# Attention score-bank rotation, and router matmul order with an unrolled threshold search

A Trainium2 kernel in raw Bass, reviewed for correctness before it was run.

## The reference

~~~python
import numpy as np
import jax
import jax.numpy as jnp
def _softmax(x, axis=-1):
    return jax.nn.softmax(x, axis=axis)
def _gelu(x):
    return jax.nn.gelu(x, approximate=True)
def _silu(x):
    return jax.nn.silu(x)
def _sigmoid(x):
    return jax.nn.sigmoid(x)
def _layernorm(x, axis=-1, eps=1e-05):
    m = jnp.mean(x, axis=axis, keepdims=True)
    v = jnp.var(x, axis=axis, keepdims=True)
    return (x - m) / jnp.sqrt(v + eps)
def _scatter_add(tgt, idx, src, axis=0):
    return tgt.at[idx].add(src)
def _segment_sum(src, seg, n):
    return jax.ops.segment_sum(src, seg, n)
kernel_name = 'mk_macaron_d2_jaxref_r4_fb6e44'
def setup_inputs(seed: int=0):
    np.random.seed(seed)
    _w = jnp.asarray
    def _L0_attn_setup():
        import jax, jax.numpy as jnp
        import numpy as np
        N_HEAD = 16
        L_PARAM = 2
        def _build_sets(T, Lp):
            sets = []
            L = 2 ** Lp
            while L <= T:
                for i in range(T // L):
                    sets.append((i * L, (i + 1) * L - 1))
                L *= 2
            return np.asarray(sets, dtype=np.int32)
        def _get_slice(x_cum, l_idx, r_idx):
            r = x_cum[:, :, r_idx, :]
            l = x_cum[:, :, l_idx - 1, :] * (l_idx >= 1)[None, None, :, None]
            return r - l
        key = jax.random.key(seed)
        k1, k2, k3 = jax.random.split(key, 3)
        B, T, C = (2, 512, 256)
        x = jax.random.normal(k1, (B, T, C), dtype=jnp.float32)
        W_attn = jax.random.normal(k2, (3 * C, C), dtype=jnp.float32) * 0.02
        W_proj = jax.random.normal(k3, (C, C), dtype=jnp.float32) * 0.02
        return {'x': x, 'W_attn': W_attn, 'W_proj': W_proj}
    _L0_attn_in = _L0_attn_setup()
    def _L0_ffn_setup():
        import jax, jax.numpy as jnp
        import numpy as np
        INT4_QMAX = 7.0
        def simulate_quantize_int4(w):
            scale = jnp.max(jnp.abs(w)) / INT4_QMAX
            q = jnp.clip(jnp.round(w / scale), -8.0, 7.0)
            return q * scale
        key = jax.random.key(seed)
        k_x, k_w, k_bias, k_a, k_b = jax.random.split(key, 5)
        d_in, features, rank = (256, 256, 16)
        x = jax.random.normal(k_x, (4, 2048, d_in), dtype=jnp.float32)
        kernel = jax.random.normal(k_w, (d_in, features), dtype=jnp.float32)
        bias = jax.random.normal(k_bias, (features,), dtype=jnp.float32)
        a = jax.random.normal(k_a, (d_in, rank), dtype=jnp.float32) * (1.0 / np.sqrt(d_in))
        b = jax.random.normal(k_b, (rank, features), dtype=jnp.float32) * 0.01
        return {'x': x, 'kernel': kernel, 'bias': bias, 'a': a, 'b': b}
    _L0_ffn_in = _L0_ffn_setup()
    def _L1_attn_setup():
        import jax, jax.numpy as jnp
        import numpy as np
        DIM = 256
        B, N = (8, 1024)
        EPS = 1e-06
        key = jax.random.key(seed)
        k1, k2, k3, k4 = jax.random.split(key, 4)
        x = jax.random.normal(k1, (B, N, DIM), dtype=jnp.float32)
        s = 1.0 / np.sqrt(DIM)
        W_qkv = jax.random.uniform(k2, (3 * DIM, DIM), jnp.float32, -s, s)
        W_out = jax.random.uniform(k3, (DIM, DIM), jnp.float32, -s, s)
        b_out = jax.random.uniform(k4, (DIM,), jnp.float32, -s, s)
        return {'x': x, 'W_qkv': W_qkv, 'W_out': W_out, 'b_out': b_out}
    _L1_attn_in = _L1_attn_setup()
    def _L1_ffn_setup():
        import jax, jax.numpy as jnp
        import numpy as np
        E, G, TOPK = (32, 16, 2)
        HID, INTER, A_INTER = (256, 512, 128)
        CAP_FACTOR = 1.25
        SCALE = 0.05
        def _stats(x):
            mean = x.mean(-1, keepdims=True)
            std = jnp.std(x, axis=-1, keepdims=True, ddof=1)
            mn = x.min(-1, keepdims=True)
            mx = x.max(-1, keepdims=True)
            l2 = jnp.linalg.norm(x, axis=-1, keepdims=True)
            sp = (jnp.abs(x) < 1e-06).astype(x.dtype).mean(-1, keepdims=True)
            return jnp.concatenate([mean, std, mn, mx, l2, sp], -1)
        key = jax.random.key(seed)
        ks = jax.random.split(key, 8)
        B, N = (4, 256)
        s = lambda k, shape, sc: jax.random.normal(k, shape, jnp.float32) * sc
        return {'x': jax.random.normal(ks[0], (B, N, HID), jnp.float32), 'r1_w': s(ks[1], (HID // 2, HID + 6), 0.02), 'r1_b': jnp.zeros((HID // 2,), jnp.float32), 'r2_w': s(ks[2], (E, HID // 2), 0.02), 'w_up': s(ks[3], (E, 2 * INTER, HID), 0.02), 'w_down': s(ks[4], (E, HID, INTER), 0.02), 'a_up': s(ks[5], (G, 2 * A_INTER, HID), 0.02), 'a_down': s(ks[6], (G, HID, A_INTER), 0.02)}
    _L1_ffn_in = _L1_ffn_setup()
    _d = {'L0_attn_x': _L0_attn_in['x'], 'L0_attn_W_attn': _L0_attn_in['W_attn'], 'L0_attn_W_proj': _L0_attn_in['W_proj'], 'L0_ffn_kernel': _L0_ffn_in['kernel'], 'L0_ffn_bias': _L0_ffn_in['bias'], 'L0_ffn_a': _L0_ffn_in['a'], 'L0_ffn_b': _L0_ffn_in['b'], 'L1_attn_W_qkv': _L1_attn_in['W_qkv'], 'L1_attn_W_out': _L1_attn_in['W_out'], 'L1_attn_b_out': _L1_attn_in['b_out'], 'L1_ffn_r1_w': _L1_ffn_in['r1_w'], 'L1_ffn_r1_b': _L1_ffn_in['r1_b'], 'L1_ffn_r2_w': _L1_ffn_in['r2_w'], 'L1_ffn_w_up': _L1_ffn_in['w_up'], 'L1_ffn_w_down': _L1_ffn_in['w_down'], 'L1_ffn_a_up': _L1_ffn_in['a_up'], 'L1_ffn_a_down': _L1_ffn_in['a_down']}
    _x0 = _d['L0_attn_x']
    _d['L0_attn_x'] = jax.random.normal(jax.random.fold_in(jax.random.key(seed), 1), (4, 1024, 256), dtype=_x0.dtype)
    del _x0
    return _d
def reference(L0_attn_x, L0_attn_W_attn, L0_attn_W_proj, L0_ffn_kernel, L0_ffn_bias, L0_ffn_a, L0_ffn_b, L1_attn_W_qkv, L1_attn_W_out, L1_attn_b_out, L1_ffn_r1_w, L1_ffn_r1_b, L1_ffn_r2_w, L1_ffn_w_up, L1_ffn_w_down, L1_ffn_a_up, L1_ffn_a_down):
    def _L0_attn_ref(x, W_attn, W_proj):
        import jax, jax.numpy as jnp
        import numpy as np
        N_HEAD = 16
        L_PARAM = 2
        def _build_sets(T, Lp):
            sets = []
            L = 2 ** Lp
            while L <= T:
                for i in range(T // L):
                    sets.append((i * L, (i + 1) * L - 1))
                L *= 2
            return np.asarray(sets, dtype=np.int32)
        def _get_slice(x_cum, l_idx, r_idx):
            r = x_cum[:, :, r_idx, :]
            l = x_cum[:, :, l_idx - 1, :] * (l_idx >= 1)[None, None, :, None]
            return r - l
        B, T, C = x.shape
        nh, hs = (N_HEAD, C // N_HEAD)
        scale = 1.0 / np.sqrt(hs).astype(np.float32)
        qkv = x @ W_attn.T
        q, k, v = jnp.split(qkv, 3, axis=2)
        q = q.reshape(B, T, nh, hs).transpose(0, 2, 1, 3)
        k = k.reshape(B, T, nh, hs).transpose(0, 2, 1, 3)
        v = v.reshape(B, T, nh, hs).transpose(0, 2, 1, 3)
        k_cum = jnp.cumsum(k, axis=2)
        v_cum = jnp.cumsum(v, axis=2)
        sets = _build_sets(T, L_PARAM)
        l_idx = jnp.asarray(sets[:, 0])
        r_idx = jnp.asarray(sets[:, 1])
        K = _get_slice(k_cum, l_idx, r_idx)
        V = _get_slice(v_cum, l_idx, r_idx)
        t = jnp.arange(T)
        mask = t[:, None] >= r_idx[None, :]
        att_logits = jnp.einsum('bhtd,bhsd->bhts', q, K) * scale
        att_logits = jnp.where(mask[None, None], att_logits, -jnp.inf)
        Lmin = 2 ** L_PARAM
        tail_len = t % Lmin + 1
        l_tail = t - tail_len + 1
        K_tail = _get_slice(k_cum, l_tail, t)
        V_tail = _get_slice(v_cum, l_tail, t)
        att_tail = jnp.sum(q * K_tail, axis=-1) * scale
        logits = jnp.concatenate([att_logits, att_tail[..., None]], axis=-1)
        att = jax.nn.softmax(logits, axis=-1)
        out = jnp.einsum('bhts,bhsd->bhtd', att[..., :-1], V) + att[..., -1:] * V_tail
        out = out.transpose(0, 2, 1, 3).reshape(B, T, C)
        return out @ W_proj.T
    def _L0_ffn_ref(x, kernel, bias, a, b):
        import jax, jax.numpy as jnp
        import numpy as np
        INT4_QMAX = 7.0
        def simulate_quantize_int4(w):
            scale = jnp.max(jnp.abs(w)) / INT4_QMAX
            q = jnp.clip(jnp.round(w / scale), -8.0, 7.0)
            return q * scale
        w = simulate_quantize_int4(kernel)
        y = jnp.einsum('bsd,df->bsf', x, w) + bias
        lora = jnp.einsum('bsr,rf->bsf', jnp.einsum('bsd,dr->bsr', x, a), b)
        return y + lora
    def _L1_attn_ref(x, W_qkv, W_out, b_out):
        import jax, jax.numpy as jnp
        import numpy as np
        DIM = 256
        B, N = (8, 1024)
        EPS = 1e-06
        qkv = jnp.einsum('bnd,ed->bne', x, W_qkv)
        q, k, v = jnp.split(qkv, 3, axis=-1)
        q = jax.nn.relu(q) + EPS
        k = jax.nn.relu(k) + EPS
        kv = jnp.einsum('bnd,bne->bde', k, v)
        z = 1.0 / (jnp.einsum('bnd,bd->bn', q, k.sum(axis=1)) + EPS)
        attn = jnp.einsum('bnd,bde,bn->bne', q, kv, z)
        return jnp.einsum('bne,fe->bnf', attn, W_out) + b_out
    def _L1_ffn_ref(x, r1_w, r1_b, r2_w, w_up, w_down, a_up, a_down):
        import jax, jax.numpy as jnp
        import numpy as np
        E, G, TOPK = (32, 16, 2)
        HID, INTER, A_INTER = (256, 512, 128)
        CAP_FACTOR = 1.25
        SCALE = 0.05
        def _stats(x):
            mean = x.mean(-1, keepdims=True)
            std = jnp.std(x, axis=-1, keepdims=True, ddof=1)
            mn = x.min(-1, keepdims=True)
            mx = x.max(-1, keepdims=True)
            l2 = jnp.linalg.norm(x, axis=-1, keepdims=True)
            sp = (jnp.abs(x) < 1e-06).astype(x.dtype).mean(-1, keepdims=True)
            return jnp.concatenate([mean, std, mn, mx, l2, sp], -1)
        B, N, C = x.shape
        xf = x.reshape(-1, C)
        T = xf.shape[0]
        cap = int(CAP_FACTOR * T / E)
        ri = jnp.concatenate([xf, _stats(xf)], -1)
        h = jax.nn.gelu(ri @ r1_w.T + r1_b, approximate=False)
        probs = jax.nn.softmax(h @ r2_w.T, -1)
        topp, topi = jax.lax.top_k(probs, TOPK)
        wnorm = topp / topp.sum(-1, keepdims=True)
        eids = jnp.arange(E)
        hit = topi[..., None] == eids
        routed = hit.any(1)
        Wc = jnp.where(hit, wnorm[..., None], 0.0).sum(1)
        score = jnp.where(routed, probs, -jnp.inf)
        idx = jnp.argsort(-score, axis=0)[:cap].T
        valid = jnp.take_along_axis(routed.T, idx, 1)
        w = jnp.take_along_axis(Wc.T, idx, 1) * valid
        xe = xf[idx]
        up = jnp.einsum('eci,eji->ecj', xe, w_up)
        gate, upv = jnp.split(up, 2, axis=-1)
        hact = jax.nn.silu(gate) * upv
        ye = jnp.einsum('ecj,eoj->eco', hact, w_down)
        out = jnp.zeros((T, C), xf.dtype).at[idx.reshape(-1)].add((w[..., None] * ye).reshape(-1, C))
        Wmask = jnp.zeros((T, E), xf.dtype).at[idx, eids[:, None]].add(w)
        gw = SCALE * Wmask.reshape(T, G, E // G).sum(-1)
        aup = jnp.einsum('tc,gjc->tgj', xf, a_up)
        ag, av = jnp.split(aup, 2, axis=-1)
        ah = jax.nn.silu(ag) * av
        ay = jnp.einsum('tgj,goj->tgo', ah, a_down)
        out = out + jnp.einsum('tg,tgo->to', gw, ay)
        return out.reshape(B, N, C)
    x = L0_attn_x
    x = x + 0.5 * _L0_ffn_ref(_layernorm(x, axis=-1), L0_ffn_kernel, L0_ffn_bias, L0_ffn_a, L0_ffn_b)
    x = x + _L0_attn_ref(_layernorm(x, axis=-1), L0_attn_W_attn, L0_attn_W_proj)
    x = x + 0.5 * _L0_ffn_ref(_layernorm(x, axis=-1), L0_ffn_kernel, L0_ffn_bias, L0_ffn_a, L0_ffn_b)
    x = x + 0.5 * _L1_ffn_ref(_layernorm(x, axis=-1), L1_ffn_r1_w, L1_ffn_r1_b, L1_ffn_r2_w, L1_ffn_w_up, L1_ffn_w_down, L1_ffn_a_up, L1_ffn_a_down)
    x = x + _L1_attn_ref(_layernorm(x, axis=-1), L1_attn_W_qkv, L1_attn_W_out, L1_attn_b_out)
    x = x + 0.5 * _L1_ffn_ref(_layernorm(x, axis=-1), L1_ffn_r1_w, L1_ffn_r1_b, L1_ffn_r2_w, L1_ffn_w_up, L1_ffn_w_down, L1_ffn_a_up, L1_ffn_a_down)
    return x
_drawn_inputs = setup_inputs
def setup_inputs(seed=0):
    import zlib
    import numpy as np
    out = dict(_drawn_inputs(seed))
    spreads = {'L1_ffn_r1_b': (0.0, 0.8)}
    factors = {'L0_ffn_a': 8.0,
     'L0_ffn_b': 8.0,
     'L1_attn_W_qkv': 8.0,
     'L1_attn_W_out': 8.0,
     'L1_attn_b_out': 8.0,
     'L1_ffn_r1_w': 8.0,
     'L1_ffn_r2_w': 8.0,
     'L1_ffn_w_up': 8.0,
     'L1_ffn_w_down': 8.0,
     'L1_ffn_a_up': 8.0,
     'L1_ffn_a_down': 8.0}
    for name, (base, spread) in spreads.items():
        noise = np.random.default_rng([zlib.crc32(name.encode()), seed]).standard_normal(out[name].shape)
        drawn = base * np.exp(spread * noise) if base else spread * noise
        out[name] = jnp.asarray(drawn.astype(out[name].dtype))
    for name, factor in factors.items():
        out[name] = (out[name] * factor).astype(out[name].dtype)
    return out
~~~

## The kernel before

This version passed the check below.

Parts that the change does not touch are left out, as marked.

~~~python
from contextlib import ExitStack
import concourse.bass as bass
from concourse import mybir
ALU = mybir.AluOpType
ACT = mybir.ActivationFunctionType
F32 = mybir.dt.float32
BF16 = mybir.dt.bfloat16
I32 = mybir.dt.int32
AX_X = mybir.AxisListType.X
RMAX = bass.bass_isa.ReduceOp.max
P = 128
BATCH, SEQ, C = 4, 1024, 256
TOKENS = BATCH * SEQ
TILES = TOKENS // P
CC = C // P
GT = 4
GROUP = GT * P
GROUPS = TILES // GT
LN_EPS = 1e-5
class Shared:
    pass
class Stage:
    def __init__(self, nc, name):
        self.nc, self.name, self.ctx, self.sems = nc, name, ExitStack(), []
    def sb(self, name, shape, dt=F32):
        return self.ctx.enter_context(self.nc.sbuf_tensor(f"{self.name}_{name}", shape, dt))
    def sem(self, name):
        self.sems.append(self.nc.alloc_semaphore(name=f"{self.name}_{name}"))
# ... lines 29 to 33 left out
class Chain:
    def __init__(self, eng, sem):
        self.eng, self.sem, self.base, self.n = eng, sem, 0, 0
    def link(self, ins):
        ins.then_inc(self.sem, 1)
        self.n += 1
        self.eng.wait_ge(self.sem, self.base + self.n)
    def enter(self, turn, per):
        self.outer, self.per = self.base + self.n, per
        self.base, self.n = turn * per + self.outer, 0
# ... lines 44 to 46 left out
def setup(nc, s, w_dram, b_dram, a_dram, lora_b_dram, x_dram):
    st = Stage(nc, "setup")
    sb, sem = st.sb, st.sem
    RANK = a_dram.shape[0]
# ... lines 51 to 64 left out
    with nc.Block(no_gpsimd_drain=True) as block:
# ... lines 66 to 74 left out
        def _(pool):
# ... lines 76 to 78 left out
            nc.gpsimd.affine_select(out=s.ident[:], in_=s.ident[:], compare_op=ALU.not_equal, fill=1.0,
                                    base=0, pattern=[[-1, P]], channel_multiplier=1).then_inc(ident_made, 1)
            pool.wait_ge(amax_made, 1)
            nc.gpsimd.partition_all_reduce(amax[:, 1:2], amax[:, 0:1], P, RMAX).then_inc(amax_all, 1)
# ... lines 83 to 115 left out
def tile_stats(nc, s, tile0):
    for k in range(GT):
        ins = nc.vector.bn_stats(s.stats[:, tile0 + k, :], s.x[:, tile0 + k, :])
    return ins
def mean_and_var(nc, chain, stats, mean, var, tmp):
    m0, m1, v0, v1 = (stats[:, :, i] for i in (1, 4, 2, 5))
    nc.vector.tensor_tensor(mean, m0, m1, ALU.add)
# ... lines 123 to 143 left out
def ffn(nc, s, name):
# ... lines 145 to 150 left out
    TURNS = GROUPS // 2
    with nc.Block(no_gpsimd_drain=True) as block:
# ... lines 153 to 187 left out
        def _(pe):
            def turn(g, b, first=False):
                pe.wait_ge(normed, g + 1)
                if not first:
                    pe.wait_ge(copied, g - 1)
                transpose_group(nc, s, 2 * b, xn[:, b]).then_inc(turned, 1)
            def multiply(g, b, first=False):
                pe.wait_ge(copied, g + 1)
                if not first:
# ... lines 197 to 216 left out
        def _(act):
            def copy(g, b, first=False):
                act.wait_ge(turned, g + 1)
                if not first:
# ... lines 221 to 228 left out
def alloc_shared(nc, s):
    s.x = nc.alloc_sbuf_tensor("x_res", [P, TILES, C], F32)
    s.stats = nc.alloc_sbuf_tensor("x_stats", [P, TILES, 6], F32)
    s.mean = nc.alloc_sbuf_tensor("mean", [P, TILES], F32)
    s.vtmp = nc.alloc_sbuf_tensor("var_tmp", [P, TILES], F32)
    s.veps = nc.alloc_sbuf_tensor("var_eps", [P, TILES], F32)
    s.rstd = nc.alloc_sbuf_tensor("rstd", [P, TILES], F32)
    s.mhalf = nc.alloc_sbuf_tensor("minus_half", [P, TILES], F32)
    s.ident = nc.alloc_sbuf_tensor("ident", [P, P], F32)
    s.identb = nc.alloc_sbuf_tensor("ident_bf16", [P, P], BF16)
    s.ffn_w = nc.alloc_sbuf_tensor("ffn_w", [P, CC, C], F32)
    s.ffn_bias = nc.alloc_sbuf_tensor("ffn_bias", [P, C], F32)
    s.ps = nc.alloc_psum_tensor("psum", [P, 8, 512], F32)
HEADS, HD = 16, 16
QUAD = 4
QUADS = HEADS // QUAD
BT = SEQ // P
BG = SEQ // GROUP
SETS = SEQ // 2
SC = SETS // P
MASKED = -1e30
NPART = 3
Q_PARTS = (0, 0, 1, 0, 2, 1)
K_PARTS = (0, 1, 0, 2, 0, 1)
MROW = len(Q_PARTS) * HD
class Use:
    def __init__(self, bank, n, per):
        self.bank, self.n, self.per = bank, n, per
    def before(self, turn):
# ... lines 258 to 260 left out
class Banks:
    def __init__(self, st):
        self.full = [st.sem(f"bank{b}_full") for b in range(8)]
        self.taken = [st.sem(f"bank{b}_taken") for b in range(8)]
        self.per = [0] * 8
    def start(self, eng):
        for count in self.full + self.taken:
            eng.sem_inc(count, 1)
    def use(self, bank):
        u = Use(bank, self.per[bank], self.per)
        self.per[bank] += 1
        return u
def attention(nc, s, wqkv_dram, wproj_dram):
# ... lines 274 to 295 left out
    NPROB = 8
# ... lines 297 to 307 left out
    q_bounce = nc.dram_tensor("q_bounce", (NPART, C, SEQ), BF16, kind="Internal").ap()
    k_bounce = nc.dram_tensor("k_bounce", (NPART, C, SETS), BF16, kind="Internal").ap()
    banks = Banks(st)
    u_T = {(g, c): banks.use(2 * g + c) for g in range(BG) for c in range(CC)}
    u_q = {(g, f): banks.use(4 + 2 * g + f) for g in range(BG) for f in range(CC)}
    u_k = {f: banks.use(f) for f in range(CC)}
    u_kt = {(g, f): banks.use(2 + 2 * g + f) for g in range(BG) for f in range(CC)}
    u_v = {j: banks.use(6 + j % 2) for j in range(SC)}
    u_vt = {k: banks.use(k) for k in range(BT // 2)}
    u_tl = banks.use(7)
    A_TILES = [(0, 1), (2, 3), (4,), (5,), (6,), (7,)]
    u_a, u_b, u_o, u_m, na, nb = {}, {}, {}, {}, 0, 0
    B_BLOCKS = [(0, 0, 0), (0, 1, 256), (1, 0, 0), (1, 1, 0), (1, 2, 0), (1, 3, 256)]
    SCHEDULE = [("A", 0, None), ("A", 1, None), ("AB", 2, 0), ("AB", 3, 1), ("B", None, 2), ("B", None, 3)]
    def steps():
        turned = None
        for _, qa, qb in SCHEDULE:
            a = [("A", qa, h, t) for h in range(QUAD) for t in range(len(A_TILES))] if qa is not None else []
            b = [("B", qb, h, t) for t in range(len(B_BLOCKS)) for h in range(QUAD)] if qb is not None else []
            for n in range(max(len(a), len(b))):
                if n == 6 and turned is not None:
                    yield ("MT", turned, None, None)
                    turned = None
                if n < len(a):
                    yield a[n]
                if n < len(b):
                    yield b[n]
            if qa is not None:
                yield ("M", qa, None, None)
                turned = qa
    STEPS = list(steps())
    for kind, q, h, t in STEPS:
        if kind == "A":
            u_a[q, h, t] = banks.use(na % 2)
            na += 1
        elif kind == "B":
            u_b[q, h, t] = banks.use(2 + nb % 3)
            nb += 1
            if h == 0 and t in (0, 2):
                u_o[q, t // 2] = banks.use(5 + t // 2)
        elif kind == "MT":
            u_m[q] = banks.use(7)
    BLOCKS = [(q, t) for kind, q, h, t in STEPS if kind == "B" and h == 0]
    B_ORDER = {(q, h, t): n for n, (q, h, t) in enumerate((q, h, t) for kind, q, h, t in STEPS if kind == "B")}
    USED_BLOCKS = sum(t not in (1, 5) for _, t in BLOCKS)
    u_ot = {k: banks.use(k % 2) for k in range(BT)}
    u_ont = {k: banks.use(2 + k % 2) for k in range(BT)}
    u_out = {k: banks.use(4 + k % 2) for k in range(BT)}
    full, taken = banks.full, banks.taken
    w_in, var_made, rstd_made, dve, pool_chain = (sem(n) for n in ("w_in", "var_made", "rstd_made", "dve", "pool_chain"))
# ... lines 358 to 365 left out
    with nc.Block(no_gpsimd_drain=True) as block:
        @block.sync
        def _(sp):
            banks.start(sp)
            sp.dma_start(w[:, :, 0:3 * C], wqkv_dram.rearrange("(k p) f -> p k f", p=P)).then_inc(w_in, 16)
            sp.dma_start(wp, wproj_dram.rearrange("(k p) f -> p k f", p=P)).then_inc(w_in, 16)
            with sp.Fori(0, BATCH) as b:
                split_n = [sp.to_reg(NPART * b + n + 1) for n in range(NPART)]
                out_all, last_used = sp.to_reg(16 * NPART * (b + 1)), sp.to_reg(banks.per[6] * b + 1)
                mT_ready = [sp.to_reg(u_m[q].after(b)) for q in range(QUADS)]
                for parts, bounce, hat, split, out_sem, in_sem, order in (
# ... lines 377 to 391 left out
        def _(pool):
            chain = Chain(pool, pool_chain)
            chain.link(nc.gpsimd.memset(mask_f[:], 0.0))
            for level in range(7):
                n, size, at = 64 >> level, 4 << level, P - (P >> level)
                for half in range(2):
                    v = mask_f[:, half * P + at:half * P + at + n]
                    chain.link(nc.gpsimd.affine_select(out=v, in_=v, compare_op=ALU.is_ge, fill=MASKED,
                                                       base=half * P - size + 1, pattern=[[-size, n]],
                                                       channel_multiplier=1))
            for half in range(2):
                v = mask_f[:, half * P + P - 1:half * P + P]
                nc.gpsimd.affine_select(out=v, in_=v, compare_op=ALU.is_ge, fill=MASKED, base=half * P - 2 * P + 1,
                                        pattern=[[0, 1]], channel_multiplier=1).then_inc(mask_made, 1)
                pool.wait_ge(mask_made, half + 1)
            chain.link(nc.gpsimd.memset(row_keep[:], 1.0))
            chain.link(nc.gpsimd.memset(tail_count[:], 1.0))
            chain.link(nc.gpsimd.memset(head_sum[:], 1.0))
            chain.link(nc.gpsimd.affine_select(out=row_keep[:, 0:1], in_=row_keep[:, 0:1], compare_op=ALU.is_ge,
                                               fill=0.0, base=P - 2, pattern=[[0, 1]], channel_multiplier=-1))
            chain.link(nc.gpsimd.affine_select(out=tail_count[:, BT - 1:BT], in_=tail_count[:, BT - 1:BT],
                                               compare_op=ALU.is_ge, fill=2.0, base=P - 2, pattern=[[0, 1]],
                                               channel_multiplier=-1))
            chain.link(nc.gpsimd.affine_select(out=head_sum[:], in_=head_sum[:], compare_op=ALU.is_ge, fill=0.0,
                                               base=0, pattern=[[-HD, HEADS // CC]], channel_multiplier=1))
            chain.link(nc.gpsimd.affine_select(out=head_sum[:], in_=head_sum[:], compare_op=ALU.is_ge, fill=0.0,
                                               base=HD - 1, pattern=[[HD, HEADS // CC]], channel_multiplier=-1))
            chain.link(nc.gpsimd.memset(k_hat[MROW:MROW + NPART].rearrange("p h t -> p (h t)"), 1.0))
            chain.link(nc.gpsimd.memset(v_aug[:], 0.0))
# ... lines 421 to 451 left out
        def _(v):
# ... lines 453 to 460 left out
            def batch(b):
                chain.base, chain.n = first + b * DVE_LINKS, 0
                for g in range(BG):
                    normalize(nc, s, xn[:, GT * g:GT * g + GT], BT * b + GT * g).then_inc(normed, 1)
# ... lines 465 to 506 left out
                                      s.ps[:, u_tl.bank, 0:BT * HEADS]).then_inc(taken[u_tl.bank], 1)
                v.wait_ge(taken[u_tl.bank], u_tl.after(b))
                for kind, q, h, t in STEPS:
                    if kind == "A":
                        u, tiles = u_a[q, h, t], A_TILES[t]
                        n = (tiles[0] // 2 + 1) * P
                        v.wait_ge(full[u.bank], u.after(b))
                        hh = q * QUAD + h
                        nc.vector.tensor_reduce(top[:, tiles[0]:tiles[-1] + 1, hh:hh + 1],
                                                s.ps[:, u.bank, 0:len(tiles) * n].rearrange("p (t n) -> p t n", n=n),
                                                AX_X, ALU.max).then_inc(taken[u.bank], 1)
                    elif kind == "M":
                        for t in (-1, -2):
                            u = u_a[q, QUAD - 1, len(A_TILES) + t]
                            v.wait_ge(taken[u.bank], u.after(b))
                        heads = slice(q * QUAD, (q + 1) * QUAD)
                        mp = m_part[:, q % 2].rearrange("p t (n h) -> p t n h", n=NPART)
                        chain.link(nc.vector.tensor_tensor(top[:, :, heads], top[:, :, heads], tail_l[:, :, heads], ALU.max))
                        if q >= 2:
                            v.wait_ge(full[7], u_m[q - 2].after(b))
                        chain.link(nc.vector.tensor_scalar(mp[:, :, 0], top[:, :, heads], -1.0, None, ALU.mult))
                        chain.link(nc.vector.scalar_tensor_tensor(out=m_res[:], in0=top[:, :, heads], scalar=-1.0,
                                                                  in1=mp[:, :, 0], op0=ALU.mult, op1=ALU.subtract))
                        chain.link(nc.vector.tensor_copy(mp[:, :, 1], m_res[:]))
                        nc.vector.tensor_tensor(mp[:, :, 2], m_res[:], mp[:, :, 1], ALU.subtract).then_inc(m_split, 1)
# ... lines 532 to 538 left out
                def update(k):
# ... lines 540 to 543 left out
                    v.wait_ge(taken[u.bank], u.after(b))
                    nc.vector.bn_stats(s.stats[:, BT * b + k, :], xk)
                for k in range(BT):
                    u = u_ot[k]
# ... lines 548 to 566 left out
            DVE_LINKS = 1 + 6 + 1 + 2 + 4 * QUADS + 2 * BT
            with v.Fori(0, BATCH) as b:
                assert batch(b) == DVE_LINKS, chain.n
        @block.tensor
        def _(pe):
# ... lines 572 to 585 left out
            def scores_a(b, q, h, t):
                u, hh = u_a[q, h, t], q * QUAD + h
                pe.wait_ge(taken[u.bank], u.before(b))
                for i, tile in enumerate(A_TILES[t]):
                    n = (tile // 2 + 1) * P
                    out = s.ps[:, u.bank, i * n:(i + 1) * n]
                    nc.tensor.matmul(out[:, n - P:n], s.identb[:], mask_ts[:, tile % 2, :], start=(i == 0), stop=False,
                                     skip_group_check=True)
                    ins = nc.tensor.matmul(out, q_hat[0:MROW, hh, tile * P:(tile + 1) * P], k_hat[0:MROW, hh, 0:n],
# ... lines 595 to 605 left out
            def values(b, q, t):
# ... lines 607 to 610 left out
                for h in range(QUAD):
                    n = B_ORDER[q, h, t]
                    pe.wait_ge(taken[u_b[q, h, t].bank], u_b[q, h, t].after(b))
                    ins = nc.tensor.matmul(s.ps[32 * h:32 * h + 32, u.bank, at:GROUP], v_aug[:, j, q * QUAD + h, :],
                                           prob[:, n % NPROB, at:GROUP], start=(j == 0), stop=(t in (1, 5)),
                                           skip_group_check=True)
                ins.then_inc(full[u.bank] if t in (1, 5) else probs_used, 1)
            def batch(b):
                for g in range(BG):
# ... lines 620 to 711 left out
        def _(act):
            SCALE = HD ** -0.5
# ... lines 714 to 771 left out
EXPERTS, INTER, GROUPS_A, A_INTER = 32, 512, 16, 128
CAP = int(1.25 * TOKENS / EXPERTS)
SLOTS = EXPERTS * CAP
SCALE_A = 0.05
HIDDEN = C // 2
STATS = 5
PAIRS = (INTER + A_INTER) // P
EQ = 4
ST_TILES = EQ * CAP // P
NO_SLOT = 2 * SLOTS
# ... lines 782 to 828 left out
def alloc_moe(nc, s):
# ... lines 830 to 835 left out
    s.e_base = sb("e_base", [P, 1], F32)
    s.same_e = sb("same_e", [P, P], F32)
    s.before_e = sb("before_e", [P, P], F32)
    s.half = sb("half", [P, TILES], F32)
    s.x_slots = nc.dram_tensor("x_slots", (SLOTS, C), F32, kind="Internal").ap()
    s.y_slots = nc.dram_tensor("y_slots", (SLOTS, C), F32, kind="Internal").ap()
# ... lines 842 to 861 left out
def route(nc, s, name, weight, gather_i, load_expert, load_adapter):
    st = Stage(nc, name)
    sb, sem = st.sb, st.sem
    TE = TILES * EXPERTS
    CHUNKS = P // EXPERTS
    CT = TILES // CHUNKS
# ... lines 868 to 877 left out
    col = sb("col", [P, 8, TILES])
    score = sb("score", [P, CHUNKS * CT * P // CHUNKS])
    above, equal, n_above, n_equal = (sb(n, [P, CT * P]) for n in ("above", "equal", "n_above", "n_equal"))
    thr, cand, bit, mask = (sb(n, [P, 1], I32) for n in ("thr", "cand", "bit", "mask"))
    count = sb("count", [P, 2])
    base = sb("base", [P, 2])
    quota = sb("quota", [P, 1])
    one = sb("one", [P, 1])
    slot = sb("slot", [P, 2, TILES])
    away = sb("away", [P, 2, TILES])
    scatter_i = sb("scatter_i", [P, 2, TILES], I32)
    names = ("var_made", "rstd_made", "mom_made", "root_made", "normed", "turned", "stat_made", "xT_copied", "kept",
             "statT_turned", "statT_copied", "hid", "hid_gelu", "logit", "logit_taken", "dve", "shifted", "exped",
             "scored", "score_turned", "score_copied", "counted", "totaled", "tied", "offset", "placed", "place_turned",
             "indexed", "scattered", "abs_made")
    (var_made, rstd_made, mom_made, root_made, normed, turned, stat_made, xT_copied, kept, statT_turned, statT_copied,
     hid, hid_gelu, logit, logit_taken, dve, shifted, exped, scored, score_turned, score_copied, counted, totaled, tied,
     offset, placed, place_turned, indexed, scattered, abs_made) = (sem(n) for n in names)
    TURNS = GROUPS // 2
    ROUNDS = 30
    with nc.Block(no_gpsimd_drain=True) as block:
        @block.sync
        def _(sp):
            for k in range(EQ):
                load_expert(sp, k, k)
                if k % 2 == 0:
                    load_adapter(sp, k // 2, k // 2)
        @block.gpsimd
        def _(pool):
            pool.wait_ge(var_made, 1)
            rstd_of(nc, s).then_inc(rstd_made, 1)
            pool.wait_ge(mom_made, 1)
            for i in range(2):
# ... lines 911 to 913 left out
            for t in range(TILES):
                for i in range(2):
                    nc.gpsimd.indirect_dma_start(
                        s.x_slots, bass.IndirectOffsetOnAxis(ap=scatter_i[:, i, t:t + 1], axis=0), xn_all[:, t, :], None,
                        bounds_check=SLOTS - 1, oob_is_err=False).then_inc(scattered, 16)
            pool.wait_ge(scattered, 16 * 2 * TILES)
        @block.scalar
        def _(act):
            def copy(g, b, first=False):
                act.wait_ge(turned, g + 1)
                if not first:
# ... lines 925 to 928 left out
                nc.scalar.copy(xn_all[:, bass.ds(g * GT, GT), :], xn[:, b]).then_inc(kept, 1)
            def absolute(g, b, first=False):
                act.wait_ge(normed, g + 1)
                if not first:
# ... lines 933 to 941 left out
            gelu(0, 0)
            with act.Fori(1, TURNS) as i:
                absolute(2 * i, 0)
                copy(2 * i, 0)
# ... lines 946 to 952 left out
            act.wait_ge(score_turned, 1)
            nc.scalar.copy(score[:], s.ps[:, 0:2, :]).then_inc(score_copied, 1)
        @block.tensor
        def _(pe):
            def turn(g, b, first=False):
                pe.wait_ge(normed, g + 1)
                if not first:
# ... lines 960 to 965 left out
                ins.then_inc(statT_turned, 1)
            def hidden(g, b, first=False):
                pe.wait_ge(xT_copied, g + 1)
                pe.wait_ge(statT_copied, g + 1)
                if not first:
                    pe.wait_ge(hid_gelu, g - 1)
                for c in range(CC):
                    nc.tensor.matmul(s.ps[:, 5 + b, :], s.r1[:, c, :], xnT[:, b, c, :], start=(c == 0), stop=False)
                nc.tensor.matmul(s.ps[:, 5 + b, :], s.r1s[:], statT[:, b], start=False, stop=True).then_inc(hid, 1)
            def logits(g, b):
                pe.wait_ge(hid_gelu, g + 1)
                pe.wait_ge(logit_taken, g)
                for k in range(GT):
                    ins = nc.tensor.matmul(s.ps[:, 7, k * EXPERTS:(k + 1) * EXPERTS], hT[:, b, k * P:(k + 1) * P],
                                           s.r2[:], start=True, stop=True)
                ins.then_inc(logit, 1)
            turn(0, 0, True)
            turn(1, 1, True)
            hidden(0, 0, True)
            turn(2, 0)
            logits(0, 0)
            hidden(1, 1, True)
            turn(3, 1)
            logits(1, 1)
            with pe.Fori(1, TURNS - 1) as i:
                for b in range(2):
                    hidden(2 * i + b, b)
                    turn(2 * i + b + 2, b)
                    logits(2 * i + b, b)
            for b in range(2):
                hidden(GROUPS - 2 + b, b)
                logits(GROUPS - 2 + b, b)
            pe.wait_ge(scored, CHUNKS)
            for g in range(CT):
                ins = nc.tensor.transpose(s.ps[:, g // 4, g % 4 * P:(g % 4 + 1) * P], above[:, g * P:(g + 1) * P], s.ident[:])
            ins.then_inc(score_turned, 1)
            pe.wait_ge(hid_gelu, GROUPS)
            with pe.Fori(0, ROUNDS) as r:
                pe.wait_ge(counted, r + 1)
                nc.tensor.matmul(s.ps[:, 5, 0:1], s.same_e[:], count[:, 0:1], start=True, stop=True).then_inc(totaled, 1)
            pe.wait_ge(tied, 1)
            nc.tensor.matmul(s.ps[:, 5, 0:1], s.same_e[:], count[:, 0:1], start=True, stop=True)
            nc.tensor.matmul(s.ps[:, 6, 0:2], s.before_e[:], count[:], start=True, stop=True).then_inc(offset, 1)
            pe.wait_ge(placed, 1)
            for g in range(CT):
                ins = nc.tensor.transpose(s.ps[:, 2 + g // 4, g % 4 * P:(g % 4 + 1) * P], n_above[:, g * P:(g + 1) * P],
                                          s.ident[:])
            ins.then_inc(place_turned, 1)
        @block.vector
        def _(v):
            chain = Chain(v, dve)
            layernorm_var(nc, chain, s, var_made)
            v.wait_ge(rstd_made, 1)
            chain.link(nc.vector.tensor_tensor(s.vtmp[:], s.rstd[:], s.rstd[:], ALU.mult))
            chain.link(nc.vector.tensor_scalar(s.veps[:], s.veps[:], -LN_EPS, None, ALU.add))
            chain.link(nc.vector.tensor_tensor(s.vtmp[:], s.vtmp[:], s.veps[:], ALU.mult))
            nc.vector.tensor_scalar(moment[:, :, 0], s.vtmp[:], C / (C - 1.0), None, ALU.mult)
            nc.vector.tensor_scalar(moment[:, :, 1], s.vtmp[:], float(C), None, ALU.mult).then_inc(mom_made, 1)
            def norm(g, b, free=True):
                if free:
                    v.wait_ge(turned, g - 1)
                    v.wait_ge(kept, g - 1)
                normalize(nc, s, xn[:, b], g * GT).then_inc(normed, 1)
            def stats(g, b, per, free=True):
                v.wait_ge(normed, g + 1)
                if free:
                    v.wait_ge(statT_turned, g - 1)
                nc.vector.tensor_copy(stat[:, b, :, 0:STATS - 1:STATS - 2], moment[:, bass.ds(g * GT, GT), :])
                nc.vector.tensor_reduce(stat[:, b, :, 1:2], xn[:, b], AX_X, ALU.min)
                nc.vector.tensor_reduce(stat[:, b, :, 2:3], xn[:, b], AX_X, ALU.max)
                v.wait_ge(abs_made, g + 1)
                for k in range(GT):
                    ins = nc.vector.tensor_scalar(small[:, b, k], size[:, b, k], 1e-6, None, ALU.is_lt, ALU.add,
                                                  accum_out=stat[:, b, k, 4:5])
                chain.link(ins)
                nc.vector.tensor_scalar(stat[:, b, :, 4:5], stat[:, b, :, 4:5], 1.0 / C, None,
                                        ALU.mult).then_inc(stat_made, 1)
            def take_logits(g, b):
                v.wait_ge(logit, g + 1)
                nc.vector.tensor_copy(prob[:, bass.ds(g * GT, GT), :],
                                      s.ps[:, 7, 0:GT * EXPERTS].rearrange("p (k e) -> p k e", e=EXPERTS)).then_inc(logit_taken, 1)
            norm(0, 0, False)
            norm(1, 1, False)
            v.wait_ge(root_made, 1)
            stats(0, 0, 0, False)
            stats(1, 1, 0, False)
            first = chain.n
            with v.Fori(1, TURNS) as i:
                chain.base, chain.n = (i - 1) * 2 + first, 0
                for b in range(2):
                    norm(2 * i + b, b)
                    stats(2 * i + b, b, 0)
                    take_logits(2 * i + b - 2, b)
                assert chain.n == 2
            chain.base, chain.n = (TURNS - 1) * 2 + first, 0
            take_logits(GROUPS - 2, 0)
            take_logits(GROUPS - 1, 1)
            v.wait_ge(logit_taken, GROUPS)
            def per_expert(c):
                return c.rearrange("p (t o) -> p t o", o=1).broadcast_to([P, TILES, EXPERTS])
            top, total, m1, m2, k1 = (col[:, i, :] for i in range(5))
            chain.link(nc.vector.tensor_reduce(top, prob[:], AX_X, ALU.max))
            nc.vector.tensor_tensor(prob[:], prob[:], per_expert(top), ALU.subtract).then_inc(shifted, 1)
            v.wait_ge(exped, 1)
# ... lines 1070 to 1085 left out
            for j in range(CHUNKS):
                chunk = slice(j * CT, (j + 1) * CT)
                nc.vector.scalar_tensor_tensor(
                    out=above[:].rearrange("p (g j e) -> p j g e", j=CHUNKS, e=EXPERTS)[:, j], in0=key[:, chunk, :],
                    scalar=-1.0, in1=prob[:, chunk, :], op0=ALU.add, op1=ALU.add).then_inc(scored, 1)
            chain.link(nc.vector.tensor_tensor(total, m1, m2, ALU.add))
            chain.link(nc.vector.reciprocal(total, total))
            chain.link(nc.vector.tensor_scalar(total, total, 0.5, None, ALU.mult))
            nc.vector.tensor_tensor(m1, m1, total, ALU.mult)
            chain.link(nc.vector.tensor_tensor(m2, m2, total, ALU.mult))
            nc.vector.memset(one[:], 1.0)
            nc.vector.memset(thr[:], 0)
            chain.link(nc.vector.memset(bit[:], 1 << (ROUNDS - 1)))
            v.wait_ge(score_copied, 1)
            first_r = chain.base + chain.n
            with v.Fori(0, ROUNDS) as r:
                chain.base, chain.n = r * 3 + first_r, 0
                chain.link(nc.vector.tensor_tensor(cand[:], thr[:], bit[:], ALU.bitwise_or))
                nc.vector.tensor_scalar(above[:], score[:], cand[:].bitcast(F32), None, ALU.is_ge, ALU.add,
                                        accum_out=count[:, 0:1]).then_inc(counted, 1)
                v.wait_ge(totaled, r + 1)
                chain.link(nc.vector.tensor_scalar(mask[:], s.ps[:, 5, 0:1], float(CAP), -1.0, ALU.is_ge, ALU.mult))
                nc.vector.scalar_tensor_tensor(out=thr[:], in0=cand[:], scalar=mask[:, 0:1], in1=thr[:],
                                               op0=ALU.bitwise_and, op1=ALU.bitwise_or)
                chain.link(nc.vector.tensor_scalar(bit[:], bit[:], 1, None, ALU.logical_shift_right))
                assert chain.n == 3
            chain.base, chain.n = ROUNDS * 3 + first_r, 0
            level = thr[:].bitcast(F32)
            nc.vector.tensor_scalar(above[:], score[:], level, None, ALU.is_gt, ALU.add, accum_out=count[:, 0:1])
            nc.vector.tensor_scalar(equal[:], score[:], level, None, ALU.is_equal, ALU.add,
                                    accum_out=count[:, 1:2]).then_inc(tied, 1)
            v.wait_ge(offset, 1)
            nc.vector.tensor_scalar(quota[:], s.ps[:, 5, 0:1], -1.0, float(CAP), ALU.mult, ALU.add)
            chain.link(nc.vector.tensor_copy(base[:], s.ps[:, 6, 0:2]))
            ones = one[:].broadcast_to([P, CT * P])
            nc.vector.tensor_tensor_scan(n_above[:], ones, above[:], base[:, 0:1], ALU.mult, ALU.add)
            chain.link(nc.vector.tensor_tensor_scan(n_equal[:], ones, equal[:], base[:, 1:2], ALU.mult, ALU.add))
            chain.link(nc.vector.scalar_tensor_tensor(out=equal[:], in0=n_equal[:], scalar=quota[:, 0:1], in1=equal[:],
                                                      op0=ALU.is_le, op1=ALU.mult))
            nc.vector.tensor_tensor(above[:], above[:], equal[:], ALU.add)
            chain.link(nc.vector.scalar_tensor_tensor(out=n_above[:], in0=n_equal[:], scalar=quota[:, 0:1],
                                                      in1=n_above[:], op0=ALU.min, op1=ALU.add))
            nc.vector.scalar_tensor_tensor(out=n_above[:], in0=n_above[:], scalar=s.e_base[:, 0:1], in1=above[:],
                                           op0=ALU.add, op1=ALU.mult).then_inc(placed, 1)
            v.wait_ge(place_turned, 1)
            place = s.ps[:, 2:4, :].rearrange("p a (g j e) -> p j (a g) e", j=CHUNKS, e=EXPERTS)
            for i, out in enumerate((pick1, pick2)):
                o4 = out[:].rearrange("p (j g) e -> p j g e", j=CHUNKS)
                chain.link(nc.vector.tensor_tensor(o4, o4, place, ALU.mult))
                chain.link(nc.vector.tensor_reduce(slot[:, i, :], out[:], AX_X, ALU.add))
            chain.link(nc.vector.tensor_scalar(away[:], slot[:], 0.0, float(NO_SLOT), ALU.is_equal, ALU.mult))
            chain.link(nc.vector.tensor_tensor(away[:], away[:], slot[:], ALU.add))
            nc.vector.tensor_scalar(scatter_i[:], away[:], -1.0, None, ALU.add).then_inc(indexed, 1)
# ... lines 1139 to 1142 left out
def experts(nc, s, name, w_up, w_down, a_up, a_down, w_in, a_in, load_expert, load_adapter):
    st = Stage(nc, name)
    sb, sem = st.sb, st.sem
    QE = EQ * CAP
    TURNS = EXPERTS // (2 * EQ)
    xg = sb("xg", [P, 2, ST_TILES, C])
    xgT = sb("xgT", [P, 2, CC, QE])
    gate = sb("gate", [P, PAIRS, CAP])
    h = sb("h", [P, 2, PAIRS, CAP])
    yT = sb("yT", [P, 2, CC, QE])
    y = sb("y", [P, 2, ST_TILES, C])
# ... lines 1154 to 1158 left out
    TWO = [(0, 1), (2, 3), (4,)]
    ORDER = []
# ... lines 1161 to 1172 left out
    for what, n in ORDER:
        if what == "up":
            for i in range(PAIRS):
                u_up[n, i] = banks.use(i)
        elif what == "down":
            u_down[n] = banks.use(5)
        else:
            for i in range(len(TWO)):
                (u_x if what == "x" else u_y)[n, i] = banks.use(6 + ring % 2)
                ring += 1
    x_view = s.x_slots.rearrange("(q k p) c -> q p k c", p=P, k=ST_TILES)
    y_view = s.y_slots.rearrange("(q k p) c -> q p k c", p=P, k=ST_TILES)
    with nc.Block(no_gpsimd_drain=True) as block:
        @block.sync
        def _(sp):
# ... lines 1188 to 1281 left out
        def _(act):
            with act.Fori(0, TURNS) as t:
                for what, n in ORDER:
                    if what == "up":
                        for i in range(PAIRS):
                            u = u_up[n, i]
                            act.wait_ge(full[u.bank], u.after(t))
                            nc.scalar.activation(gate[:, i, :], s.ps[:, u.bank, 0:CAP], ACT.Silu).then_inc(silu, 1)
                    elif what == "down":
                        u, q, k = u_down[n], n // EQ, n % EQ
                        act.wait_ge(full[u.bank], u.after(t))
                        nc.scalar.copy(yT[:, q, :, k * CAP:(k + 1) * CAP],
                                       s.ps[:, u.bank, 0:CC * CAP].rearrange("p (c n) -> p c n", n=CAP)).then_inc(taken[u.bank], 1)
                    else:
                        q = n
# ... lines 1297 to 1309 left out
        def _(v):
            with v.Fori(0, TURNS) as t:
                for n in range(2 * EQ):
                    for i in range(PAIRS):
                        u = u_up[n, i]
                        v.wait_ge(silu, 2 * EQ * PAIRS * t + n * PAIRS + i + 1)
                        nc.vector.scalar_tensor_tensor(
                            out=h[:, n % 2, i, :], in0=gate[:, i, :], scalar=1.0 if i < INTER // P else SCALE_A,
                            in1=s.ps[:, u.bank, CAP:2 * CAP], op0=ALU.mult, op1=ALU.mult).then_inc(taken[u.bank], 1)
    st.close()
def combine(nc, s, name, weight, gather_i, out):
    st = Stage(nc, name)
    RING = 8
# ... lines 1323 to 1325 left out
    with nc.Block(no_gpsimd_drain=True) as block:
# ... lines 1327 to 1335 left out
        def _(pool):
            for t in range(TILES):
                if t >= RING:
                    pool.wait_ge(added, t - RING + 1)
                for i in range(2):
                    nc.gpsimd.indirect_dma_start(got[:, t % RING, i, :], None, s.y_slots,
                                                 bass.IndirectOffsetOnAxis(ap=gather_i[:, i, t:t + 1], axis=0),
                                                 bounds_check=SLOTS - 1, oob_is_err=False).then_inc(got_in[t % RING], 16)
        @block.vector
        def _(v):
# ... lines 1346 to 1355 left out
ATTN_EPS = 1e-6
def linear_attention(nc, s, wqkv_dram, wout_dram, bout_dram):
    st = Stage(nc, "lin")
    sb, sem = st.sb, st.sem
    RING = 4
# ... lines 1361 to 1382 left out
    with nc.Block(no_gpsimd_drain=True) as block:
# ... lines 1384 to 1401 left out
        def _(v):
# ... lines 1403 to 1405 left out
            def above_zero(b, u, out, src):
                v.wait_ge(full[u.bank], u.after(b))
                return nc.vector.tensor_scalar(out, src, 0.0, ATTN_EPS, ALU.max, ALU.add)
            def batch(b, last=False):
                for k, u in u_kv.items():
                    v.wait_ge(v_made, BT * b + k + 1)
# ... lines 1412 to 1534 left out
def kernel(L0_attn_x, L0_attn_W_attn, L0_attn_W_proj, L0_ffn_kernel, L0_ffn_bias, L0_ffn_a, L0_ffn_b, L1_attn_W_qkv,
# ... lines 1536 to 1559 left out
    for name, a in laid_out.items():
        arrays[f"in_{name}"] = np.ascontiguousarray(a)
        tensors[name] = nc.dram_tensor(f"in_{name}", a.shape, F32, kind="ExternalInput").ap()
    out = nc.dram_tensor("out", (TOKENS, C), F32, kind="ExternalOutput").ap()
# ... lines 1564 to 1567 left out
~~~

## The change

In attention, the row-max scores of the first two head quads run with no exponent scores beside them, and the exponent scores of the last two quads run with no row-max scores. The change lets whichever kind runs alone rotate over five PSUM banks (0 to 4) instead of two or three, so TensorE can run further ahead. In the router, each group's logits matmul moves ahead of the next transpose group. The 30-round threshold search becomes five trips of six rounds, with the bit shift done while the vector engine waits for the total.

~~~diff
--- before.py
+++ after.py
@@ -337,12 +337,12 @@
                 turned = qa
     STEPS = list(steps())
     for kind, q, h, t in STEPS:
         if kind == "A":
-            u_a[q, h, t] = banks.use(na % 2)
+            u_a[q, h, t] = banks.use(na % (5 if q < 2 else 2))
             na += 1
         elif kind == "B":
-            u_b[q, h, t] = banks.use(2 + nb % 3)
+            u_b[q, h, t] = banks.use(2 + nb % 3 if q < 2 else nb % 5)
             nb += 1
             if h == 0 and t in (0, 2):
                 u_o[q, t // 2] = banks.use(5 + t // 2)
         elif kind == "MT":
@@ -515,9 +515,9 @@
                         nc.vector.tensor_reduce(top[:, tiles[0]:tiles[-1] + 1, hh:hh + 1],
                                                 s.ps[:, u.bank, 0:len(tiles) * n].rearrange("p (t n) -> p t n", n=n),
                                                 AX_X, ALU.max).then_inc(taken[u.bank], 1)
                     elif kind == "M":
-                        for t in (-1, -2):
+                        for t in range(-5, 0):
                             u = u_a[q, QUAD - 1, len(A_TILES) + t]
                             v.wait_ge(taken[u.bank], u.after(b))
                         heads = slice(q * QUAD, (q + 1) * QUAD)
                         mp = m_part[:, q % 2].rearrange("p t (n h) -> p t n h", n=NPART)
@@ -894,8 +894,9 @@
      hid, hid_gelu, logit, logit_taken, dve, shifted, exped, scored, score_turned, score_copied, counted, totaled, tied,
      offset, placed, place_turned, indexed, scattered, abs_made) = (sem(n) for n in names)
     TURNS = GROUPS // 2
     ROUNDS = 30
+    UNROLL = 6
     with nc.Block(no_gpsimd_drain=True) as block:
         @block.sync
         def _(sp):
             for k in range(EQ):
@@ -981,29 +982,30 @@
                 ins.then_inc(logit, 1)
             turn(0, 0, True)
             turn(1, 1, True)
             hidden(0, 0, True)
+            logits(0, 0)
             turn(2, 0)
-            logits(0, 0)
             hidden(1, 1, True)
+            logits(1, 1)
             turn(3, 1)
-            logits(1, 1)
             with pe.Fori(1, TURNS - 1) as i:
                 for b in range(2):
                     hidden(2 * i + b, b)
+                    logits(2 * i + b, b)
                     turn(2 * i + b + 2, b)
-                    logits(2 * i + b, b)
             for b in range(2):
                 hidden(GROUPS - 2 + b, b)
                 logits(GROUPS - 2 + b, b)
             pe.wait_ge(scored, CHUNKS)
             for g in range(CT):
                 ins = nc.tensor.transpose(s.ps[:, g // 4, g % 4 * P:(g % 4 + 1) * P], above[:, g * P:(g + 1) * P], s.ident[:])
             ins.then_inc(score_turned, 1)
             pe.wait_ge(hid_gelu, GROUPS)
-            with pe.Fori(0, ROUNDS) as r:
-                pe.wait_ge(counted, r + 1)
-                nc.tensor.matmul(s.ps[:, 5, 0:1], s.same_e[:], count[:, 0:1], start=True, stop=True).then_inc(totaled, 1)
+            with pe.Fori(0, ROUNDS // UNROLL) as r:
+                for k in range(UNROLL):
+                    pe.wait_ge(counted, UNROLL * r + k + 1)
+                    nc.tensor.matmul(s.ps[:, 5, 0:1], s.same_e[:], count[:, 0:1], start=True, stop=True).then_inc(totaled, 1)
             pe.wait_ge(tied, 1)
             nc.tensor.matmul(s.ps[:, 5, 0:1], s.same_e[:], count[:, 0:1], start=True, stop=True)
             nc.tensor.matmul(s.ps[:, 6, 0:2], s.before_e[:], count[:], start=True, stop=True).then_inc(offset, 1)
             pe.wait_ge(placed, 1)
@@ -1025,9 +1027,9 @@
                 if free:
                     v.wait_ge(turned, g - 1)
                     v.wait_ge(kept, g - 1)
                 normalize(nc, s, xn[:, b], g * GT).then_inc(normed, 1)
-            def stats(g, b, per, free=True):
+            def stats(g, b, free=True):
                 v.wait_ge(normed, g + 1)
                 if free:
                     v.wait_ge(statT_turned, g - 1)
                 nc.vector.tensor_copy(stat[:, b, :, 0:STATS - 1:STATS - 2], moment[:, bass.ds(g * GT, GT), :])
@@ -1046,16 +1048,16 @@
                                       s.ps[:, 7, 0:GT * EXPERTS].rearrange("p (k e) -> p k e", e=EXPERTS)).then_inc(logit_taken, 1)
             norm(0, 0, False)
             norm(1, 1, False)
             v.wait_ge(root_made, 1)
-            stats(0, 0, 0, False)
-            stats(1, 1, 0, False)
+            stats(0, 0, False)
+            stats(1, 1, False)
             first = chain.n
             with v.Fori(1, TURNS) as i:
                 chain.base, chain.n = (i - 1) * 2 + first, 0
                 for b in range(2):
                     norm(2 * i + b, b)
-                    stats(2 * i + b, b, 0)
+                    stats(2 * i + b, b)
                     take_logits(2 * i + b - 2, b)
                 assert chain.n == 2
             chain.base, chain.n = (TURNS - 1) * 2 + first, 0
             take_logits(GROUPS - 2, 0)
@@ -1097,19 +1099,20 @@
             nc.vector.memset(thr[:], 0)
             chain.link(nc.vector.memset(bit[:], 1 << (ROUNDS - 1)))
             v.wait_ge(score_copied, 1)
             first_r = chain.base + chain.n
-            with v.Fori(0, ROUNDS) as r:
-                chain.base, chain.n = r * 3 + first_r, 0
-                chain.link(nc.vector.tensor_tensor(cand[:], thr[:], bit[:], ALU.bitwise_or))
-                nc.vector.tensor_scalar(above[:], score[:], cand[:].bitcast(F32), None, ALU.is_ge, ALU.add,
-                                        accum_out=count[:, 0:1]).then_inc(counted, 1)
-                v.wait_ge(totaled, r + 1)
-                chain.link(nc.vector.tensor_scalar(mask[:], s.ps[:, 5, 0:1], float(CAP), -1.0, ALU.is_ge, ALU.mult))
-                nc.vector.scalar_tensor_tensor(out=thr[:], in0=cand[:], scalar=mask[:, 0:1], in1=thr[:],
-                                               op0=ALU.bitwise_and, op1=ALU.bitwise_or)
-                chain.link(nc.vector.tensor_scalar(bit[:], bit[:], 1, None, ALU.logical_shift_right))
-                assert chain.n == 3
+            with v.Fori(0, ROUNDS // UNROLL) as r:
+                chain.base, chain.n = r * 3 * UNROLL + first_r, 0
+                for k in range(UNROLL):
+                    chain.link(nc.vector.tensor_tensor(cand[:], thr[:], bit[:], ALU.bitwise_or))
+                    nc.vector.tensor_scalar(above[:], score[:], cand[:].bitcast(F32), None, ALU.is_ge, ALU.add,
+                                            accum_out=count[:, 0:1]).then_inc(counted, 1)
+                    nc.vector.tensor_scalar(bit[:], bit[:], 1, None, ALU.logical_shift_right)
+                    v.wait_ge(totaled, UNROLL * r + k + 1)
+                    chain.link(nc.vector.tensor_scalar(mask[:], s.ps[:, 5, 0:1], float(CAP), -1.0, ALU.is_ge, ALU.mult))
+                    chain.link(nc.vector.scalar_tensor_tensor(out=thr[:], in0=cand[:], scalar=mask[:, 0:1], in1=thr[:],
+                                                              op0=ALU.bitwise_and, op1=ALU.bitwise_or))
+                assert chain.n == 3 * UNROLL
             chain.base, chain.n = ROUNDS * 3 + first_r, 0
             level = thr[:].bitcast(F32)
             nc.vector.tensor_scalar(above[:], score[:], level, None, ALU.is_gt, ALU.add, accum_out=count[:, 0:1])
             nc.vector.tensor_scalar(equal[:], score[:], level, None, ALU.is_equal, ALU.add,
~~~

## The check

The check is the build for the chip, then a run in the instruction-level simulator with its race detector on. The run must end, and the outputs must be finite and agree with the reference within bounds. The ways it can end:

A. it passes
B. a data race: two accesses to the same memory (SBUF, PSUM or DRAM) that nothing orders, a PSUM bank conflict among them
C. a semaphore race: a wait that different increments can meet, or an increment or clear that is not ordered with a wait and can change what the wait sees
D. deadlock or hang: instructions wait on each other for ever, whether the build finds the cycle, the simulator stops, or the run times out
E. NaN or inf turns up in an output or on the way
F. wrong values: finite, but they differ from the reference by more than the check allows
G. a read of memory that was never written or still holds another tile's data, or an access out of bounds
H. the build refuses the kernel: no space, an operand or instruction that the hardware rules do not allow, or a check of the builder such as low-precision accumulation
I. the chip stops the program with an error

## The review, before the run

**Attention banks.**
- `SCHEDULE` runs A(0) and A(1) alone, then A(2) with B(0) and A(3) with B(1), then B(2) and B(3) alone.
- The mixed phases keep A on `na % 2` (banks 0, 1) and B on `2 + nb % 3` (banks 2 to 4). Only the solo phases use all five. Banks 5, 6 and 7 are untouched.
- `banks.use` is called in `STEPS` order, and `before`/`after` take their numbers from the shared `per`, so counts follow the new assignment. `banks.per[6]` is unchanged.
- A and B now share banks, so `taken[bank]` is raised by the vector reduce for A and by B's reader. Use n is written only after `pe.wait_ge(taken[u.bank], u.before(b))`, so increments stay strictly sequential and no wait is ambiguous.

**Phase boundaries.**
- A(1) ends with na=43..47 on banks 3,4,0,1,2. A(2) starts on bank 0 (previous use na=45) and bank 1 (na=46). B(0) starts on bank 2 (na=47). All of these are reduced before `M` of quad 1.
- B(1) ends with nb=45,46,47 on banks 2,3,4. B(2) starts with nb=48 on bank 3 and nb=49 on bank 4, a spacing of two instead of three.
- Exponents 46 and 47 are in block 11. With `NPROB = 8` their slots need the values of block 9, which the old spacing of three already required before block 11's last score. No cycle follows.
- nb=50 and 51 take banks 0 and 1 after na=94 and 95 are reduced.
- `u_ot[0]` follows nb=95 on bank 0, which is earlier in `STEPS`.
- The first A uses of banks 2, 3 and 4 follow `u_vt[2]`, `u_vt[3]` and `u_kt[1, 0]`. Their issue code is not shown, but banks 0 and 1 already had A after `u_vt`.

**`M` waits.** `range(-5, 0)` selects tiles 1 to 5 of the last head. For q=0 that is na=19..23, banks 4,0,1,2,3, so every rotating bank is covered. For q≥2 it covers banks 0 and 1 repeatedly. All increments are the vector engine's own and already issued.

**PSUM contents.** `start=(i == 0)` clears the whole bank's bits, so a bank's previous kind of use does not leak into A. B already followed other uses on its banks.

**Router order.**
- PE now runs turn(g+1), hidden(g), logits(g), turn(g+2).
- logits(g) needs `hid_gelu` g+1 and `logit_taken` g.
- take_logits(g-1) follows norm(g+1) and stats(g+1), which need no turn past g.
- gelu(g) must not sit behind copy(g+2) on ScalarE. The visible lines (gelu(0) before the loop, then absolute and copy of 2i) fit copy(g+1), gelu(g), and turn(g+1) is already issued.
- This is the place that deserves the least trust, because the rest of that ScalarE loop is omitted. If gelu(2i-1) came after copy(2i+1), PE would hang.
- hT reuse is safe: hidden(g) still follows logits(g-1). Bank 7 keeps its `logit_taken` wait.

**Threshold loop.**
- 30 // 6 = 5 trips of 6 rounds, so none are lost. PE and vector both use `UNROLL * r + k + 1`, giving 1 to 30.
- Links per round are cand, mask and thr: 3, so 18 per trip. The base `r * 3 * UNROLL + first_r` and the final `ROUNDS * 3 + first_r` agree.
- The shift of `bit` is not linked. Its earlier reader, cand, is complete. Its next reader comes after the linked mask and thr instructions, which complete later on the same engine. The old loop covered thr through the linked shift in the same way.
- PE overwrites bank 5 only after the next `counted`, which follows the linked mask read. `count` is rewritten only after `totaled`.
- The arithmetic is the same in every round, and thr is linked before `level` is read.

**Rest.** The removed `per` argument of `stats` was unused and all calls are updated. No new SBUF, operand shapes or dtypes appear. The index expressions match forms already used, such as `(i - 1) * 2 + first`.

Chances: A 86%, B 3%, C 2%, D 5%, E 0.5%, F 1.5%, G 0.5%, H 1%, I 0.5%.

Forecast: A

## The result

The version passed the check.

## Which parts matter

Each of these was run through the same check:

- the change without its part at lines 341 to 344 (from `u_a[q, h, t] = banks.use(na % 2)`) of the kernel before: passed the check
- the change without its part at lines 1003 to 1005 (from `with pe.Fori(0, ROUNDS) as r:`) of the kernel before: passed the check
- the change without its part at lines 1057 to 1111 (from `stats(2 * i + b, b, 0)`) of the kernel before: passed the check

## Why

**Banks shared by row-max and exponent scores.** A row-max score first runs `pe.wait_ge(taken[u.bank], u.before(b))`; the code that writes the exponent scores is left out of the print. The bank and the use number of both kinds come from `banks.use`, called in `STEPS` order. A bank that passes from one kind to the other therefore stays one counted sequence, whichever engine raises `taken`.

Each quad has 24 scores of a kind.
- Quad 1's row-max scores end at na=47 on bank 2. Quad 2 starts at na=48 on bank 0, last used by na=45.
- Exponent scores of quad 1 end at nb=45, 46, 47 on banks 2, 3, 4. Quad 2 starts at nb=48 on bank 3 and nb=49 on bank 4, a gap of two.
- That gap asks for exponents 46 and 47. With `NPROB = 8` their slots last held 38 and 39, in block 9. The old gap of three already needed exponent 44, whose slot held 36, also block 9, before score 47. The tighter gap asks for the values of no later block.

With the part at lines 341 to 344 left out, the check also passes, so the new assignment is not needed for correctness. That run keeps the longer `M` wait, which shows that the wait is harmless with two banks.

**The wait before `M`.** For q=0, `range(-5, 0)` names na=19 to 23 on banks 4, 0, 1, 2, 3. The earlier reduces on a bank are covered by that bank's later count. Keeping `(-1, -2)` would have waited there only on banks 2 and 3, and `top` would be read with no wait on the last reduces of banks 4, 0 and 1 themselves. That variant was not run.

**Router order.** `logits(g)` needs `logit_taken` at g, raised by `take_logits(g - 1)`. In the vector program that call follows `norm(g + 1)` and `stats(g + 1)`, which need no turn past g. TensorE has issued turn(g+1) by then. If ScalarE placed gelu(1) behind copy(3), `logits(1)` would wait for that gelu, while copy(3) waited for turn(3), which now follows `logits(1)`. The pass rules that order out. The reorder alone was not run.

**Threshold search.** Five trips of six rounds give waits 1 to 30 on both engines. Each round links cand, mask and thr, so a trip adds 18, and `ROUNDS * 3 + first_r` is right afterwards. An `UNROLL` of 7 would give four trips and 84 links against a base of 90, and the vector engine would wait for ever (not run). Leaving out the TensorE loop change, or the vector loop change, passes each time. The plain and unrolled sides meet the same counts and can be mixed.

The shift of `bit` carries no semaphore. The cand that reads the old value is linked before it. The next cand comes after the linked mask and thr, issued later on the same engine. The old loop covered thr by the linked shift in the same way. Linking only the shift in the new order would have left thr with no later link before the next cand (not run).

**The `stats` signature.** Read literally, the run without lines 1057 to 1111 keeps `def stats(g, b, free=True)` and the call `stats(2 * i + b, b, 0)`. The 0 would then bind to `free` and skip the `statT_turned` wait. That run passed. From group 3 on, `take_logits(g - 3)` comes earlier in the vector program and waits for `logits(g - 3)`, which TensorE issues after turn(g-2). For group 2 the printed lines do not show what orders it, nor whether the definition was restored in that run.

**Not settled.** The `M` wait and the logits order were not removed singly. No time is shown.

## On a chip

The shift of `bit` relies on later linked Vector instructions to cover it. The Trainium skill, in "VectorE: DVE Perf Modes", says a same-engine read after write can be stale on trn2 with no semaphore, and that one intervening Vector instruction removed this in the cases measured; here mask and thr stand between, so the code fits that observation, but nothing shown ran this loop on a chip. Nor does anything shown say whether the wider bank rotation or the unrolling saves time there.

## The review in hindsight

The forecast was right. The deciding step for attention was working the change of modulus out with numbers: nb=48 on bank 3 and nb=49 on bank 4, "a spacing of two instead of three", followed by the check that the old spacing already needed block 9 freed before block 11's last score. That closed the one place where the spacing within one kind of score is tighter than before; the new hand-overs of a bank between kinds were listed beside it.

For the `M` step, listing na=19..23 against banks 4, 0, 1, 2, 3 showed that the lengthened wait covers every rotating bank. For the search, counting 3 links per round, 18 per trip and waits 1 to 30 on both engines settled it, and the runs with one side's loop left out agree.

It named ScalarE's order of gelu against copy as the place of least trust and said exactly which order would hang. That order could not be read from the lines shown, and the pass shows it was not present.

## What to carry to other kernels

When a ring of banks changes size part-way through a schedule, compute the spacing at each switch, and check that each one that became tighter, hand-overs to another kind of use included, waits on nothing that is issued later. Also check that any wait meant to cover the last uses names every bank in the wider ring, or names the last of those uses where all are compute instructions of one engine. When a loop with counted semaphores is unrolled, multiply trips and rounds out to the same wait values on both engines, and links per trip out to the base used after the loop; here either side alone could be unrolled and still pass, with the waits running from 1 to 30 on both sides.
